# A change to a kernel

A Trainium2 kernel in raw Bass. Each change is traced through the code before it is run; then its result is given, and at the end why.

## The inputs

From the reference program:

~~~python
kernel_name = 'mk_recurrent_d2_jaxref_r8_2ba5a2'
~~~

The reference program's inputs, by name, type and shape:

~~~text
L0_attn_x: float32 [2, 1024, 128]
L0_attn_Wq: float32 [128, 128]
L0_attn_bq: float32 [128]
L0_attn_Wk: float32 [128, 128]
L0_attn_bk: float32 [128]
L0_attn_Wv: float32 [128, 128]
L0_attn_bv: float32 [128]
L0_attn_Wp: float32 [128, 128]
L0_attn_bp: float32 [128]
L0_attn_bias_table: float32 [249, 16]
L0_attn_temperature: float32 [1]
L0_ffn_router_w: float32 [8, 128]
L0_ffn_expert_bias: float32 [8]
L0_ffn_w1: float32 [8, 256, 128]
L0_ffn_w3: float32 [8, 256, 128]
L0_ffn_w2: float32 [8, 128, 256]
L0_ffn_sw1: float32 [2, 256, 128]
L0_ffn_sw3: float32 [2, 256, 128]
L0_ffn_sw2: float32 [2, 128, 256]
L1_attn_W_Q: float32 [128, 128]
L1_attn_W_K: float32 [128, 128]
L1_attn_W_V: float32 [128, 128]
L1_attn_W_O: float32 [128, 128]
L1_ffn_ln1_w: float32 [128]
L1_ffn_ln1_b: float32 [128]
L1_ffn_ln2_w: float32 [128]
L1_ffn_ln2_b: float32 [128]
L1_ffn_smha_sim: float32 [128, 8]
L1_ffn_smha_gates: float32 [8]
L1_ffn_q_proj: float32 [8, 128, 128]
L1_ffn_k_proj: float32 [8, 128, 128]
L1_ffn_v_proj: float32 [8, 128, 128]
L1_ffn_o_proj: float32 [8, 128, 128]
L1_ffn_moe_sim: float32 [128, 8]
L1_ffn_moe_gates: float32 [8]
L1_ffn_w1: float32 [8, 128, 128]
L1_ffn_w2: float32 [8, 128, 128]
~~~

## The kernel

This version passes the check below. Parts that the changes do not touch are left out, as marked.

~~~python
import math
from contextlib import ExitStack
import concourse.bass as bass
from concourse import mybir
F32 = mybir.dt.float32
BF16 = mybir.dt.bfloat16
F32R = mybir.dt.float32r
ALU = mybir.AluOpType
ACT = mybir.ActivationFunctionType
AX = mybir.AxisListType
P = 128
C = 128
BATCH, SEQ = 2, 1024
TOK = BATCH * SEQ
NT = TOK // P
NC = TOK // 512
HEADS, HD = 16, 8
HG = 4
NG = HEADS // HG
GROUPS = BATCH * NG
KT = SEQ // P
PARTS = 3
PAIRS = HG // 2
HALVES = 2 * GROUPS
ROWS = 6 * HD
# ... lines 26 to 32 stand in the diff
FFN_LAG = 3
LEAD_FROM, LEAD_REST = 10, 8
LEAD_SCORES = 2 * (UNITS - LEAD_FROM) + LEAD_REST
SCORES_A_HALF = 26
REL = 249
DREV = 384
NEG = -1.0e30
LN_EPS = 1e-5
class Chain:
    def __init__(self, eng, sem):
        self.eng, self.sem, self.n, self.term = eng, sem, 0, 0
    def link(self, ins):
        self.n += 1
        ins.then_inc(self.sem, 1)
        self.eng.wait_ge(self.sem, self.term + self.n)
    def enter(self, it, per):
        self.start, self.per, self.term = self.n, per, it * per
    def leave(self, iters):
        assert self.n - self.start == self.per, (self.n - self.start, self.per)
        self.n, self.term = self.start + self.per * iters, 0
def t_steps(layer, H):
    h = H % 2
    if layer == 0:
        return [(kt, 0) for kt in range(KT)]
    return [(kt, max(0, kt - 4 * h) * P) for kt in range(4 * h + 4)]
def s_units(layer, H):
    h = H % 2
    out = []
    for q in ((2, 3, 0, 1) if h == 0 else (4, 5, 6, 7)):
        width = SEQ if layer == 0 else (q + 1) * P
        for kh in range(2):
            w = min(512, width - 512 * kh)
            if w > 0:
                out += [("S", H, 2 * pr + hh, q, kh, w) for pr in range(PAIRS) for hh in range(2)]
# ... lines 67 to 81 left out
def stands_before(layer, H, stream, ends):
    if layer == 0:
# ... lines 84 to 86 left out
def s_stream(layer):
    stream, late, ends = [], [], []
    for H in range(HALVES):
        for n, what in enumerate(s_units(layer, H)):
# ... lines 91 to 95 left out
        late += [("K", H, COMBINE_AFTER), ("M", H, MAX_AFTER[layer])]
# ... lines 97 to 101 left out
def two_halves(layer, H):
    return layer == 0 or H % 2 == 1
def cost(what):
    return what[5] + 60 if what[0] == "S" else 200
def s_plan(layer):
    stream, ends = s_stream(layer)
    marks = [min(stands_before(layer, H, stream, ends), len(stream)) if H + 1 < HALVES else len(stream) for H in range(HALVES)]
    plan = []
    for H in range(HALVES):
        part = stream[marks[H]:marks[H + 1] if H + 1 < HALVES else len(stream)]
        steps = t_steps(layer, H)
        t_total, total = sum(512 - off for _, off in steps), sum(cost(x) for x in part)
        here, done, i, t_done = [[] for _ in steps], 0, 0, 512 - steps[0][1]
        for what in part:
            while i < len(steps) - 1 and done * t_total >= total * t_done and not (layer == 0 and second_of_pair(what)):
                i += 1
                t_done += 512 - steps[i][1]
            here[i].append(what)
            done += cost(what)
        if layer == 1 and H == COMB_HALF:
            here[2].append(("C",))
        plan.append(here)
    return stream[:marks[0]], plan
def ring_of(layer):
    first, plan = s_plan(layer)
    place, n = {}, 0
    for what in first + [w for H in plan for step in H for w in step]:
        if what[0] != "K":
            place[what] = n
            n += 1
# ... lines 132 to 138 stand in the diff
VALUES_AT = 6
MULTIPLY = {}
for _n, (_first, _per) in enumerate(((7, 2), (11, 4), (15, 2), (19, 4))):
    for _e in range(EXP):
        MULTIPLY.setdefault(_first + _e // _per, []).append((_n, _e))
SUMS_AT = {12: 0, 14: 1, 20: 2, 22: 3}
STEPS = 23
CHAIN_0 = {"hs": 14, "stats": 15, "sqrt": 15, "norm": 16, "z": 17, "split": 19, "rows": 18, "logits": 19, "gate": 20, "comb": 21}
CHAIN_1 = {"hs": 22, "stats": 23, "sqrt": 23, "norm": 23, "z": 26, "split": 29, "rows": 28, "logits": 30, "gate": 31, "comb": 33}
def turn_places():
    order = []
    def chain(b, plan, n):
        if n == plan["hs"]:
            order.extend([("hs", 2 * b), ("hs", 2 * b + 1)])
        if n == plan["z"]:
            order.extend([("z", 2 * b), ("z", 2 * b + 1)])
        for name in ("rows", "logits", "comb"):
            if n == plan[name]:
                order.append((name, b))
    for i in range(STEPS + 2 * EXP):
        if 2 <= i < TILES + 2:
            order.extend([("P", i - 2, part) for part in range(1 + ((i - 2) % KT >= 4))])
        chain(0, CHAIN_0, i)
        chain(1, CHAIN_1, i)
    return {what: n for n, what in enumerate(order)}
TURN = turn_places()
def block_net(nc, a, out):
    ctx = ExitStack()
    with ctx:
# ... lines 168 to 174 left out
        k_dram = [dram(f"k_dram{l}", (GROUPS * HG, TROWS, SEQ), BF16) for l in range(2)]
# ... lines 176 to 178 left out
        PS = ctx.enter_context(nc.psum_tensor("PS", [P, 8 * 512], F32))
        def bank(n, lo=0, hi=512):
            return PS[:, n * 512 + lo:n * 512 + hi]
        xT = sb("xT", [P, TOK])
# ... lines 183 to 236 left out
        q_at = [[4 * (G % 4) for G in range(GROUPS)], [4 * G for G in range(GROUPS)]]
        k_at = [[48 + 4 * (G % 4) for G in range(GROUPS)], [48, 52, 56, 60, 32, 36, 40, 44]]
        Qs = [[bf(k, 4).rearrange("p (r t) -> p r t", r=PAIRS) for k in q_at[l]] for l in range(2)]
        Ks = [[bf(k, 4).rearrange("p (r t) -> p r t", r=PAIRS) for k in k_at[l]] for l in range(2)]
# ... lines 241 to 244 left out
        Pr = at(80, 16).rearrange("p (s q) -> p s q", s=8)
# ... lines 246 to 248 left out
        xtok = at(32, 8).rearrange("p (t c) -> p t c", t=NT)
# ... lines 250 to 320 left out
        tr_ps, tr_ev = sem("tr_ps"), sem("tr_ev")
# ... lines 322 to 338 left out
        att = [{n: sem(f"{n}{l}") for n in (
            "ld0", "ld1", "ld2", "ld3", "m_ld",
            "ring_full", "ring_free", "st_ps", "e_done", "av_done", "o_ev", "mx_ready", "mp_ready", "v_staged",
            "sum_in", "sum_inv", "sum_out", "rb_in", "r_done", "pj_ps", "pj_ev")}
            for l in range(2)]
        h_ld = [sem(f"h_ld{s}") for s in range(NG)]
        rw_in = [sem(f"rw_in{e}") for e in range(EXP)]
        x_made, x_used, x_ev, vt_ps, vt_ev = (sem(n) for n in ("x_made", "x_used", "x_ev", "vt_ps", "vt_ev"))
        s1_ps, s1_max, s1_exp, s1_p, turn_full, o1_ps, o1_ev = (sem(n) for n in (
            "s1_ps", "s1_max", "s1_exp", "s1_p", "turn_full", "o1_ps", "o1_ev"))
        turn_free = [sem(f"turn_free{n}") for n in range(2)]
        ew_split, ehi_made, elo_made, n2hi_made, n2lo_made, mw_hi, mw_split = (sem(n) for n in (
            "ew_split", "ehi_made", "elo_made", "n2hi_made", "n2lo_made", "mw_hi", "mw_split"))
        ox_made, ox_used, hs_ev = sem("ox_made"), sem("ox_used"), sem("hs_ev")
        i_ps, i_gelu, i_g, i_used, moe_ev = (sem(n) for n in ("i_ps", "i_gelu", "i_g", "i_used", "moe_ev"))
        fin_silu, fin_x, fin_ps, fin_ev, stored = (sem(n) for n in ("fin_silu", "fin_x", "fin_ps", "fin_ev", "stored"))
        FIRST_LOADS, LATE_LOADS = 8, 20
        first_units, unit_plan, place, n_units, ring_bank, ring_before = [], [], [], [], [], []
        for l in range(2):
            first_part, planned = s_plan(l)
            first_units.append(first_part)
            unit_plan.append(planned)
            where, count = ring_of(l)
            place.append(where)
            n_units.append(count)
            banks, before = ring_banks(l, first_part, count)
            ring_bank.append(banks)
# ... lines 366 to 371 stand in the diff
            return 1 <= expert_of(k) <= EXP
        def gated_before(k):
            return k - 2 * NC
        def part_of(k):
            return k % (2 * NC) // 2
        def steps_before(l, H):
            return sum(len(t_steps(l, K)) for K in range(H))
        def last_s(l, H):
            return max(place[l][w] for w in s_units(l, H)) + 1
        def two_before(l, H):
            return sum(1 for K in range(H + 1) if two_halves(l, K))
        def sum_step(l, H):
            return 3 if H % 2 == 0 or l == 0 else 4
        def turn_bank(what, lo=0, hi=512):
            return bank(4 + TURN[what] % 2, lo, hi)
        def wait_turn(eng, what):
            eng.wait_ge(turn_full, TURN[what] + 1)
        def wait_read(eng, what):
            eng.wait_ge(turn_free[TURN[what] % 2], TURN[what] // 2 + 1)
        def read_sem(what):
            return turn_free[TURN[what] % 2]
        def chunk(n):
            return slice(512 * n, 512 * (n + 1))
        def value_bank(b, c):
            return bank((3, 7)[c] if b == 0 else 6 + c)
# ... lines 397 to 405 left out
        def load_group(eng, l, G, pieces=range(4)):
            for piece in pieces:
                hh = piece // 2
                dr, rows, at_ = ((q_dram[l], ROWS, q_at[l]), (k_dram[l], TROWS, k_at[l]))[piece % 2]
                src = bass.AP(tensor=dr.tensor, offset=(G * HG + hh) * rows * SEQ,
                              ap=[[SEQ, rows], [2 * rows * SEQ, PAIRS], [1, SEQ]])
                dst = bf(at_[G], 4)[64 * hh:64 * hh + rows, :].rearrange("p (r t) -> p r t", r=PAIRS)
                eng.dma_start(dst, src).then_inc(att[l][f"ld{G // 2}"], 16)
# ... lines 414 to 416 left out
        def store_qk(eng, l, b):
            eng.wait_ge(split_done, 4 * l + 2 * b + 1)
            for part, row, times in Q_ROWS:
                src = qspb[b][:, part, :] if l else qsp[:, part, b * SEQ:(b + 1) * SEQ]
                for n in range(times):
                    dst = bass.AP(tensor=q_dram[l].tensor, offset=(b * HEADS * ROWS + (row + n) * HD) * SEQ,
# ... lines 423 to 425 left out
            for row, parts in K_ROWS:
                for n in range(parts):
                    dst = bass.AP(tensor=k_dram[l].tensor, offset=(b * HEADS * TROWS + (row + n) * HD) * SEQ,
                                  ap=[[TROWS * SEQ, HEADS], [SEQ, HD], [1, SEQ]])
# ... lines 430 to 433 left out
        def _(sp):
            x_v = a["L0_attn_x"].rearrange("b (t p) c -> p (b t) c", p=P)
            for c in range(NC):
                sp.dma_start(xtok[:, 4 * c:4 * c + 4, :], x_v[:, 4 * c:4 * c + 4, :]).then_inc(x_in[c], 16)
# ... lines 438 to 466 left out
            def load_bias(G):
                for j in range(HG):
                    row = 64 * (j % 2)
                    src = bass.AP(tensor=drev_dram.tensor, offset=(G * HG + j) * 2 * PARTS * DREV,
                                  ap=[[1, 64], [DREV, 2 * PARTS], [1, 256]])
                    sp.dma_start(Hst[G][row:row + 64, j // 2, :, :], src).then_inc(h_ld[G], 16)
            def max_rows(l, H):
                A, G, h = att[l], H // 2, H % 2
# ... lines 475 to 477 left out
                for j in range(HG):
                    row, first = 64 * (j % 2) + ROWS, 12 * (PAIRS * (j % 2) + j // 2)
                    dst = Qs[l][G][row:row + PARTS, j // 2, 512 * h:512 * (h + 1)].rearrange("p (q t) -> p q t", t=P)
# ... lines 481 to 485 left out
            def sums_back(l, H):
                A = att[l]
# ... lines 488 to 494 left out
            def attention_feed(l, then):
                A = att[l]
                for H in range(LAG[l]):
                    max_rows(l, H)
                    if H == 0:
                        then.get(-1, nothing)()
                for H in range(HALVES):
# ... lines 502 to 507 left out
                    then.get(H, nothing)()
                sums_out(l, HALVES - 1)
                sums_back(l, HALVES - 1)
            def nothing():
# ... lines 512 to 527 left out
            def first_feed():
                A = att[0]
                for n, part in enumerate(lead):
# ... lines 531 to 553 left out
            for l in range(2):
                dst = bass.AP(tensor=k_dram[l].tensor, offset=ROWS * SEQ, ap=[[TROWS * SEQ, GROUPS * HG], [SEQ, PARTS], [1, SEQ]])
# ... lines 556 to 593 left out
            def rw_behind(H, *experts):
                sp.wait_ge(att[1]["st_ps"], HG * steps_before(1, H + 1))
# ... lines 596 to 599 left out
            sp.wait_ge(att[1]["st_ps"], HG * steps_before(1, HALVES))
# ... lines 601 to 622 left out
        def _(pool):
# ... lines 624 to 653 left out
            def attention(l):
                A = att[l]
                pool.wait_ge(v_ev, 4 * (l + 1))
                def stage(G):
                    if G >= 2:
                        pool.wait_ge(A["av_done"], steps_before(l, 2 * (G - 1)))
                    src = V[:, G, :, :].rearrange("p k (j c) -> p k j c", j=HG)
                    g.tensor_copy(Vst[:, G % 2, :, :, 0:HD], src).then_inc(A["v_staged"], 1)
# ... lines 662 to 676 left out
                def normalise(H):
                    G, h = H // 2, H % 2
                    pool.wait_ge(A["rb_in"], 16 * (H + 1))
                    g.tensor_tensor(OT[:, G, 512 * h:512 * (h + 1)], Osb[:, h, :], RB[l][:, h, :], ALU.mult).then_inc(A["r_done"], 1)
                stage(0)
                if l == 0:
                    for n, part in enumerate(lead):
# ... lines 684 to 713 left out
            def weights_split(n, half):
                w = fw[:, n * 1024 + 512 * half:n * 1024 + 512 * half + 512]
                hi = w_hi_lo[:, n * 1024 + 512 * half:n * 1024 + 512 * half + 512]
                lo = fw_lo[:, n * 1024 + 512 * half:n * 1024 + 512 * half + 512]
# ... lines 718 to 720 left out
                for k in (0, 256):
                    own.link(g.tensor_copy(hi[:, k:k + 256], w[:, k:k + 256]))
                    g.tensor_tensor(lo[:, k:k + 256], w[:, k:k + 256], hi[:, k:k + 256], ALU.subtract).then_inc(ew_split, 1)
# ... lines 724 to 759 left out
        def _(act):
            s = nc.scalar
            def copies(first, dst, count_from):
                for c in range(NC):
                    act.wait_ge(tr_ps, count_from + c + 1)
                    s.activation(dst(c), bank(first + c), ACT.Copy).then_inc(tr_ev, 1)
# ... lines 766 to 778 left out
            def gate_exps(n):
                act.wait_ge(gx_ready, n)
                gated = gate_bufs(n - 1)[3]
                s.activation(gated[:, :, :], gated[:, :, :], ACT.Exp).then_inc(ge_ready, 1)
            def attention(l, loads):
                A = att[l]
                def evac(H):
                    act.wait_ge(A["av_done"], steps_before(l, H + 1))
                    if H >= 2:
                        act.wait_ge(A["r_done"], H - 1)
                    s.activation(Osb[:, H % 2, :], bank(7), ACT.Copy).then_inc(A["o_ev"], 1)
                m = 0
                if -1 in loads:
                    loads[-1]()
                if l == 0:
                    for k in range(2, UNITS):
                        gate_half(k)
                    act.wait_ge(y_done, UNITS)
                    for c in range(NC):
                        s.activation(n1T[:, chunk(c)], bank(4 + c), ACT.Silu).then_inc(y_ev, 1)
                for H in range(HALVES):
                    if H in loads:
                        loads[H]()
                    for i, (kt, off) in enumerate(t_steps(l, H)):
                        n = steps_before(l, H) + i
                        if l == 0 and H == HALVES - 1 and i == 6:
                            batch_root(0)
                        if n >= 2:
                            act.wait_ge(A["av_done"], n - 1)
# ... lines 808 to 814 stand in the diff
                        if l == 1 and H == GATE_HALF + 2 and i == 1:
                            gate_exps(2)
                        if l == 1 and (H, i) in TAIL[:EXP]:
                            upper_part(TAIL.index((H, i)))
                evac(HALVES - 1)
            def upper_part(x):
                act.wait_ge(x_made, x + 1)
                wait_unit_used(act, x)
                s.activation(unit_x(x)[0], Xe[x % 2], ACT.Copy).then_inc(ehi_made, 1)
            def root_var(n):
                act.wait_ge(var_ready, n)
                s.activation(small[:, 2, :], small[:, 1, :], ACT.Sqrt).then_inc(rstd_ready, 1)
            def batch_root(b):
                part = slice(KT * b, KT * (b + 1))
                act.wait_ge(var_ready, 2 + b)
                s.activation(small[:, 2, part], small[:, 1, part], ACT.Sqrt).then_inc(rstd_ready, 1)
            def root_squares(n):
                act.wait_ge(ss_ready, n)
                s.activation(gl[:, n, 128:152], gl[:, n, 128:152], ACT.Sqrt).then_inc(norm_ready, 1)
            def weights_hi(q):
                act.wait_ge(w13_in[q % 2], 16 * (q // 2 + 1))
                if q >= 2:
                    act.wait_ge(h3_ps, 2 * NC * (q - 1))
                s.activation(w_r[:, q % 2, 0, :], w13[:, q % 2, :], ACT.Copy).then_inc(whi_made, 1)
            def gate_half(k):
# ... lines 840 to 847 left out
            copies(4, lambda c: xT[:, 512 * c:512 * (c + 1)], 0)
# ... lines 849 to 864 left out
            s.activation(gl[:, 0, 0:2 * EXP], erow[:, 1:3, :].rearrange("p a e -> p (a e)"), ACT.Exp, scale=-1.0).then_inc(gate_exp, 1)
            def next_group(l, G, pieces=range(4)):
                if G % 2 and pieces[0] == 0:
                    act.wait_ge(att[l][f"ld{G // 2}"], 64)
                load_group(act, l, G, pieces)
# ... lines 870 to 886 left out
            for c in range(NC):
                act.wait_ge(tr_ps, 16 + c + 1)
                s.activation(n1T[:, 512 * c:512 * (c + 1)], bank(4 + c), ACT.Identity, bias=ln_b[0], scale=ln_w[0]).then_inc(tr_ev, 1)
            act.wait_ge(tr_ev, 20)
# ... lines 891 to 902 left out
            def last_rows():
                act.wait_ge(comb_stored, 32)
                act.wait_ge(att[1]["st_ps"], HG * steps_before(1, HALVES - 2))
# ... lines 906 to 908 left out
            def piece_and(G, pieces, n, name):
                next_group(1, G, pieces)
# ... lines 911 to 973 left out
            for i in range(STEPS):
# ... lines 975 to 978 left out
                if i < TILES:
# ... lines 980 to 984 left out
                    s.activation(P1[i % 2][:, 0:w], PS[:, 1024 * (i % 2):1024 * (i % 2) + w], ACT.Exp,
# ... lines 986 to 999 left out
            for b in range(BATCH):
                for u in range(2 * EXP):
                    U = 16 * b + u
                    if b == 0:
                        chain(1, CHAIN_1, STEPS + u)
                    act.wait_ge(i_ps, U + 1)
                    if U < 4:
                        act.wait_ge(ox_made, 4 * EXP)
                    else:
                        act.wait_ge(i_g, U - 3)
                    s.activation(ga[:, U % 4, :], bank(U % 4), ACT.Gelu).then_inc(i_gelu, 1)
# ... lines 1011 to 1016 left out
        @block.vector
        def _(dve):
            own = Chain(dve, dve_own)
            v = nc.vector
            mean, var, rs, dd = small[:, 0, :], small[:, 1, :], small[:, 2, :], small[:, 3, :]
            def layer_norm(n, src, dst, ready=None):
                for t in range(NT):
                    if ready and t % 4 == 0:
                        ready(t // 4)
                    ins = v.bn_stats(stats[:, t, :], src[:, t, :])
                own.link(ins)
                own.link(v.tensor_tensor(dd, stats[:, :, 1], stats[:, :, 4], ALU.add))
                own.link(v.tensor_scalar(mean, dd, 0.5, None, ALU.mult))
                own.link(v.tensor_tensor(dd, stats[:, :, 1], stats[:, :, 4], ALU.subtract))
                own.link(v.scalar_tensor_tensor(dd, dd, 0.25, dd, ALU.mult, ALU.mult))
                own.link(v.tensor_tensor(var, stats[:, :, 2], stats[:, :, 5], ALU.add))
                own.link(v.scalar_tensor_tensor(var, var, 1.0 / C, dd, ALU.mult, ALU.add))
                v.tensor_scalar(var, var, LN_EPS, None, ALU.add).then_inc(var_ready, 1)
                dve.wait_ge(rstd_ready, n)
                own.link(v.reciprocal(rs, rs))
                for t in range(NT):
                    ins = v.tensor_scalar(dst[:, t, :], src[:, t, :], mean[:, t:t + 1], rs[:, t:t + 1], ALU.subtract, ALU.mult)
                    if t % 4 == 3:
                        ins.then_inc(z_ready, 1)
            def batch_norm(b, st):
                part = slice(KT * b, KT * (b + 1))
# ... lines 1043 to 1049 stand in the diff
                own.link(ins)
                own.link(v.tensor_tensor(d_, st[:, :, 1], st[:, :, 4], ALU.add))
                own.link(v.tensor_scalar(m_, d_, 0.5, None, ALU.mult))
                own.link(v.tensor_tensor(d_, st[:, :, 1], st[:, :, 4], ALU.subtract))
                own.link(v.scalar_tensor_tensor(d_, d_, 0.25, d_, ALU.mult, ALU.mult))
                own.link(v.tensor_tensor(v_, st[:, :, 2], st[:, :, 5], ALU.add))
                own.link(v.scalar_tensor_tensor(v_, v_, 1.0 / C, d_, ALU.mult, ALU.add))
                v.tensor_scalar(v_, v_, LN_EPS, None, ALU.add).then_inc(var_ready, 1)
                dve.wait_ge(rstd_ready, 2 + b)
                own.link(v.reciprocal(r_, r_))
                for t in range(KT * b, KT * (b + 1)):
                    ins = v.tensor_scalar(ztok[:, t, :], xtok[:, t, :], small[:, 0, t:t + 1], small[:, 2, t:t + 1], ALU.subtract, ALU.mult)
                    if t % 4 == 3:
                        ins.then_inc(z_ready, 1)
            def split_rest(l, b):
                part = slice(b * SEQ, (b + 1) * SEQ)
                pairs = ((q32b[b], qspb[b]), (k32b[b], kspb[b])) if l else (
                    (q32[:, part], qsp[:, :, part]), (k32[:, part], ksp[:, :, part]))
                for n, (src, dst) in enumerate(pairs):
                    dve.wait_ge(hi_done, 4 * l + 2 * b + n + 1)
                    v.tensor_tensor(src, src, dst[:, 0, :], ALU.subtract).then_inc(rest_done, 1)
                for n, (src, dst) in enumerate(pairs):
                    dve.wait_ge(mid_done, 4 * l + 2 * b + n + 1)
                    v.tensor_tensor(dst[:, 2, :], src, dst[:, 1, :], ALU.subtract).then_inc(split_done, 1)
            def tokens(n):
                return slice(0, NT) if n < 2 else slice(KT * (n - 2), KT * (n - 1))
# ... lines 1076 to 1207 left out
            def unit(x, end):
# ... lines 1209 to 1216 left out
                if x >= 1 and x != EXP or x == end:
                    hi, lo = unit_x(x - 1)
                    dve.wait_ge(ehi_made, x)
                    v.tensor_tensor(lo, Xe[(x - 1) % 2], hi, ALU.subtract).then_inc(elo_made, 1)
            def attention(l):
                A = att[l]
                def sequence(units):
                    for what in units:
# ... lines 1225 to 1231 left out
                        U = place[l][what]
                        dve.wait_ge(A["ring_full"], U + 1)
                        if what[0] == "S":
                            _, H, j, q, kh, w = what
                            n = 8 * (j % 2) + 4 * (j // 2) + q % 4
                            v.reduce_max(mx[:, H % 2, kh, n:n + 1], bank(ring_bank[l][U], 0, w), axis=AX.X, negate=True).then_inc(A["ring_free"], 1)
                        elif what[0] == "M":
# ... lines 1239 to 1241 left out
                            v.tensor_copy(mrow[:, H % 2, :], bank(ring_bank[l][U], 0, P)[0:48, :]).then_inc(A["ring_free"], 1)
                        else:
                            v.tensor_copy(combT[:, :], bank(ring_bank[l][U], 0, P)).then_inc(A["ring_free"], 1)
# ... lines 1245 to 1250 left out
                if l == 0:
                    for n, part in enumerate(lead):
# ... lines 1253 to 1279 left out
            layer_norm(1, xtok, ztok, x_ready)
# ... lines 1281 to 1334 left out
            def projected(c):
# ... lines 1336 to 1339 left out
                v.tensor_tensor(xT[:, part], xT[:, part], n1T[:, part], ALU.add).then_inc(att[0]["pj_ev"], 1)
            def normalised(b):
                for c in (2 * b, 2 * b + 1):
                    dve.wait_ge(tr_ps, 10 + 4 * b + c % 2 + 1)
                    v.tensor_copy(xnT[:, 512 * c:512 * (c + 1)], bank((0, 4)[b] + c % 2)).then_inc(tr_ev, 1)
# ... lines 1345 to 1419 left out
            for b in range(BATCH):
                for u in range(2 * EXP):
                    U, e, c = 16 * b + u, u // 2, u % 2
                    if b == 0:
                        chain(1, CHAIN_1, STEPS + u)
                    dve.wait_ge(i_gelu, U + 1)
                    if U >= 4:
                        dve.wait_ge(i_used, U - 3)
                    dve.wait_ge(rw_in[e], (48 if e >= 6 else 32) + 16 * b)
                    v.tensor_tensor(gg[:, U % 4, :], ga[:, U % 4, :], rwb[e][:, chunk(2 * b + c)], ALU.mult).then_inc(i_g, 1)
# ... lines 1430 to 1432 left out
            for c in range(NC):
# ... lines 1434 to 1436 left out
                v.tensor_tensor(hsT[:, part], hsT[:, part], xT[:, part], ALU.add).then_inc(fin_x, 1)
        @block.tensor
        def _(pe):
            def mm(out_, lhsT, rhs, start=True, stop=True):
                return nc.tensor.matmul(out_, lhsT, rhs, start=start, stop=stop)
            def split_mm(out_, w, x, start=True, stop=True):
                mm(out_, w[0], x[0], start=start, stop=False)
                mm(out_, w[0], x[1], start=False, stop=False)
                return mm(out_, w[1], x[0], start=False, stop=stop)
            def transposes(src, first, ready, chunks=range(NC)):
                for c in chunks:
                    ready(c)
                    for k in range(4):
                        ins = nc.tensor.transpose(bank(first + c, P * k, P * (k + 1)), src(4 * c + k), ident[:, :])
                    ins.then_inc(tr_ps, 1)
            def project_qk(l, q_first, k_first, ready):
                for b in range(BATCH):
                    for w, first, done in ((wq, q_first, q_ps), (wk, k_first, k_ps)):
                        for c in (2 * b, 2 * b + 1):
                            ready(c)
                            mm(bank(first + c), w[:, l, :], xnT[:, 512 * c:512 * (c + 1)]).then_inc(done, 1)
            def project_v(l, first, ready):
                for c in range(NC):
                    ready(c)
                    for k in range(4):
                        t = 4 * c + k
                        ins = mm(bank(first + c, P * k, P * (k + 1)), xnT[:, t * P:(t + 1) * P], wv[:, l, :])
# ... lines 1464 to 1467 left out
            def gate_rows(n, srcT, b_rows, b_out):
# ... lines 1469 to 1471 left out
                for c in range(NC):
                    part = slice(512 * c, 512 * (c + 1))
                    dst = PS[32 * c:32 * (c + 1), 512 * b_rows:512 * (b_rows + 1)]
                    ins = mm(dst, router[:, n, :], srcT[:, part], stop=not n)
                    if n:
                        ins = mm(dst, sum_col[:, :], sq[:, part], start=False)
                ins.then_inc(rows_ps, 1)
                if n:
                    pe.wait_ge(setup_done, 2)
                    mm(bank(5, 0, EXP), ones[:, :], simsq[:, n - 1, :])
# ... lines 1482 to 1485 left out
            def attention(l):
                A = att[l]
                def flip_of(row, half):
                    return (flip, flip_sw)[(half + row // 64) % 2][row:row + 64, :]
                def s_adds(what, dst):
                    _, H, j, q, kh, w = what
                    G, pr, row = H // 2, j // 2, 64 * (j % 2)
                    if l == 0 and q < 2 and kh == 1:
                        h0 = 256 if q == 0 else 384
                        pieces = []
                        for part in range(PARTS):
                            for half in range(2):
                                rows = slice(64 - 64 * half, P - 64 * half) if (part, half) != (PARTS - 1, 1) else slice(0, P)
                                pieces.append((dst[rows, h0:512], flip_of(row, half)[:, rows], Hst[G % NG][row:row + 64, pr, PARTS * half + part, 0:512 - h0]))
                        return pieces
                    if l == 1 and q // 4 == kh:
                        return [(dst[:, w - P:w], m_[row:row + 64, :], o_[row:row + 64, :])
                                for m_, o_ in zip(*((mask_kq, mask_kq_sw), (identb, identb_sw)) if row == 0 else
                                                  ((mask_kq_sw, mask_kq), (identb_sw, identb)))]
                    return []
                def s_main(what, dst, alone):
                    _, H, j, q, kh, w = what
                    G, pr, row = H // 2, j // 2, 64 * (j % 2)
                    return mm(dst, Qs[l][G][row:row + ROWS, pr, q * P:(q + 1) * P], Ks[l][G][row:row + ROWS, pr, 512 * kh:512 * kh + w], stop=alone)
                def add_in_turn(adds, done):
                    for n in range(len(adds[0])):
                        for dst, weights, moving in (adds[0][n], adds[1][n]):
                            ins = mm(dst, weights, moving, start=False, stop=n == len(adds[0]) - 1)
                            if n == len(adds[0]) - 1:
                                ins.then_inc(done, 1)
                def wait_ring(U):
                    if ring_before[l][U] is not None:
                        pe.wait_ge(A["ring_free"], ring_before[l][U] + 1)
                def ring_unit(what):
                    if what[0] == "K":
                        return
                    U = place[l][what]
# ... lines 1523 to 1534 left out
                    if what[0] == "S":
                        dst = bank(ring_bank[l][U], 0, what[5])
                        adds = s_adds(what, dst)
                        if l == 1 or not adds:
                            wait_ring(U)
                            ins = s_main(what, dst, not adds)
                            for n, (dst, weights, moving) in enumerate(adds):
                                ins = mm(dst, weights, moving, start=False, stop=n == len(adds) - 1)
                            ins.then_inc(A["ring_full"], 1)
                        elif first_of_pair(what):
                            other = what[:2] + (what[2] + 1,) + what[3:]
                            assert place[l][other] == U + 1
                            dst2 = bank(ring_bank[l][U + 1], 0, what[5])
                            wait_ring(U)
                            s_main(what, dst, False)
                            wait_ring(U + 1)
                            s_main(other, dst2, False)
                            add_in_turn((adds, s_adds(other, dst2)), A["ring_full"])
                        return
                    wait_ring(U)
                    if what[0] == "M":
                        mm(bank(ring_bank[l][U], 0, P)[0:48, :], mparts[:, what[1] % 2, :], identb[:, :]).then_inc(A["ring_full"], 1)
                    else:
                        nc.tensor.transpose(bank(ring_bank[l][U], 0, P), gate_bufs(1)[4][:, :, :].rearrange("p e t -> p (e t)"),
                                            ident[:, :]).then_inc(A["ring_full"], 1)
                def st_adds(H, i, j, dst):
                    kt, off = t_steps(l, H)[i]
                    G, h, pr, row = H // 2, H % 2, j // 2, 64 * (j % 2)
                    wide = range(1 if kt == KT - 2 else 2) if l == 0 and h == 0 and kt >= KT - 2 else ()
                    if wide:
                        pieces = []
                        for q in wide:
                            x0 = P * (len(wide) - 1 - q)
                            for part in range(PARTS):
                                for half in range(2):
                                    cols = slice(64 - 64 * half, P - 64 * half)
                                    pieces.append((dst[:, q * P + cols.start:q * P + cols.stop],
                                                   Hst[G % NG][row:row + 64, pr, PARTS * half + part, x0:x0 + P], flip_of(row, half)[:, cols]))
                        return pieces
                    if l == 1 and kt * P == 512 * h + off:
                        return [(dst[:, 0:P], o_[row:row + 64, :], m_[row:row + 64, :])
                                for o_, m_ in zip(*((identb, identb_sw), (mask_kq, mask_kq_sw)) if row == 0 else
                                                  ((identb_sw, identb), (mask_kq_sw, mask_kq)))]
                    return []
                def st_main(H, i, j, alone):
# ... lines 1580 to 1593 stand in the diff
                            ins = mm(dst, weights, moving, start=False, stop=n == len(adds) - 1)
                        ins.then_inc(A["st_ps"], 1)
# ... lines 1596 to 1602 stand in the diff
                    G = H // 2
                    n = steps_before(l, H) + i
                    pe.wait_ge(A["e_done"], HG * (n + 1))
                    if i == 0:
                        pe.wait_ge(A["v_staged"], G + 1)
                        if H:
                            pe.wait_ge(A["o_ev"], H)
                    for j in range(HG):
                        ins = mm(PS[32 * j:32 * (j + 1), 7 * 512 + off:8 * 512], Vst[:, G % 2, kt, j, :],
                                 Pr[:, (HG * n + j) % 8, 0:512 - off], start=i == 0, stop=i == len(steps) - 1)
                    ins.then_inc(A["av_done"], 1)
                if l == 0:
                    for n, part in enumerate(lead):
                        if n == 4:
                            comb_T(0, 1)
                        if n == LEAD_FROM:
                            pe.wait_ge(cb_ev, 1)
                        if n < UNITS:
                            gate_product(n)
                        for what in part:
                            ring_unit(what)
                        if n < UNITS:
                            linear_product(n)
                        if FFN_LAG <= n < UNITS + FFN_LAG:
                            down_product(n - FFN_LAG)
                    pe.wait_ge(y_ev, NC)
                else:
# ... lines 1630 to 1632 left out
                    pe.wait_ge(tr_ev, 20)
# ... lines 1634 to 1641 left out
                        todo = unit_plan[l][H][i]
                        n = len(todo)
                        for j in range(HG):
                            st_step(H, i, j)
                            if j == 2 and before:
                                av_step(*before)
                            for what in todo[n * j // HG:n * (j + 1) // HG]:
                                ring_unit(what)
                            if l == 1 and (H, i) in TAIL[2:EXP + 2] and j != 2:
                                expert_unit(TAIL.index((H, i)) - 2, {0: (0,), 1: (1,), 3: (2,)}[j])
                        before = (H, i)
                        if l == 0 and H == HALVES - 1:
                            first_projection(i)
                av_step(*before)
                pe.wait_ge(A["ring_free"], n_units[l])
            def first_projection(i):
                if i == 0:
                    pe.wait_ge(att[0]["ring_free"], n_units[0])
                    pe.wait_ge(att[0]["r_done"], HALVES // 2)
                if i < 4:
                    c = i // 2
                    for g in (2 * (i % 2), 2 * (i % 2) + 1):
                        ins = mm(bank(c), wo[:, 0, g, :], OT[:, g, 512 * c:512 * (c + 1)], start=g == 0, stop=g == NG - 1)
                    if i % 2:
                        ins.then_inc(att[0]["pj_ps"], 1)
                if i in (3, 4):
# ... lines 1668 to 1674 stand in the diff
                for w, first, done in ((wq, (4, 0)[b], q_ps), (wk, (6, 2)[b], k_ps)):
                    for c in range(2):
                        mm(bank(first + c), w[:, 1, :], xnT[:, 1024 * b + 512 * c:1024 * b + 512 * (c + 1)]).then_inc(done, 1)
            def token_values(b):
                for c in range(2):
                    for k in range(4):
                        t = KT * b + 4 * c + k
                        ins = mm(bank((0, 6)[b] + c, P * k, P * (k + 1)), xnT[:, t * P:(t + 1) * P], wv[:, 1, :])
                    ins.then_inc(v_ps, 1)
            def expert_unit(x, projections=range(3)):
                n, e = x // EXP, x % EXP
                if 0 in projections:
                    if x == 0:
                        pe.wait_ge(ew_split, 12)
                        pe.wait_ge(att[1]["ring_free"], n_units[1])
                    pe.wait_ge(elo_made, x + 1)
                for p in projections:
                    ins = split_mm(bank(4 * (n % 2) + p), [w_e_hi[p][:, e, :], w_e_lo[p][:, e, :]], unit_x(x),
                                   start=e == 0, stop=e == EXP - 1)
                if 2 in projections:
                    ins.then_inc(x_used, 1)
            def project_out(l, c, dst):
                pe.wait_ge(att[l]["r_done"], 15 if l == 0 else (8, 8, 15, 16)[c])
                if l == 0 and c == 3:
                    pe.wait_ge(last_norm, 1)
                for g in range(NG):
                    ins = mm(dst, wo[:, l, g, :], OT[:, (c // 2) * NG + g, 512 * (c % 2):512 * (c % 2 + 1)],
# ... lines 1702 to 1704 left out
            transposes(lambda t: xtok[:, t, :], 4, lambda c: pe.wait_ge(x_in[c], 16))
            transposes(lambda t: ztok[:, t, :], 0, lambda c: pe.wait_ge(z_ready, c + 1))
            pe.wait_ge(w_in, 16 * FIRST_LOADS)
            project_qk(0, 4, 0, lambda c: pe.wait_ge(tr_ev, 4 + c + 1))
# ... lines 1709 to 1728 left out
            def down_product(k):
# ... lines 1730 to 1736 left out
                mm(bank(4 + part_of(k)), w2[:, e % 4, columns(k, 0)], fu[:, k % 4, :], start=e == 0 and k % 2 == 0,
# ... lines 1738 to 1742 left out
            pe.wait_ge(tr_ev, 10)
            pe.wait_ge(const_done, 2)
            mm(bank(3), sum_rows[:, :], Osb[:, 1, :]).then_inc(last_sums, 1)
            project_out(0, 2, bank(2))
            pe.wait_ge(tr_ev, 12)
            pe.wait_ge(att[0]["e_done"], HG * steps_before(0, HALVES))
# ... lines 1749 to 1755 left out
            pe.wait_ge(tr_ev, 16)
# ... lines 1757 to 1769 left out
            for x in range(EXP, NC * EXP):
                if x == EXP:
# ... lines 1772 to 1774 left out
                    pe.wait_ge(att[1]["e_done"], HG * steps_before(1, HALVES))
# ... lines 1776 to 1793 left out
            def scores(i):
# ... lines 1795 to 1798 left out
                lo = 1024 * (i % 2)
                for k0 in range(0, w, 512):
                    k1 = min(w, k0 + 512)
                    ins = mm(PS[:, lo + k0:lo + k1], qT[b][:, qt * P:(qt + 1) * P], kT[b][:, k0:k1], stop=k1 != w)
                ins = mm(PS[:, lo + w - P:lo + w], identb[:, :], mask_qk[:, :], start=False)
# ... lines 1804 to 1814 left out
            def attended(n):
# ... lines 1816 to 1824 left out
                for kt in range(4 * half + 4):
                    off = max(0, kt - 4 * half) * P
                    ins = mm(bank(6, off, 512), vtok[b][:, kt, :], PT[half][:, kt, off:512], start=kt == 0, stop=kt == 4 * half + 3)
                ins.then_inc(o1_ps, 1)
            def second_chain(b, plan, n):
# ... lines 1830 to 1844 left out
                if n == plan["rows"]:
# ... lines 1846 to 1849 left out
                    for c in (2 * b, 2 * b + 1):
                        dst = PS[32 * c:32 * (c + 1), 512 * b0:512 * (b0 + 1)]
                        mm(dst, router[:, 2, :], xnT[:, chunk(c)], stop=False)
                        ins = mm(dst, sum_col[:, :], zz2[b][:, chunk(c % 2)], start=False)
                    ins.then_inc(turn_full, 1)
                if n == plan["logits"]:
# ... lines 1856 to 1861 left out
                    mm(turn_bank(what, free, free + EXP), ones[:, :], simsq[:, 1, :]).then_inc(turn_full, 1)
# ... lines 1863 to 1869 left out
            for i in range(STEPS):
# ... lines 1871 to 1878 left out
                for n, e in MULTIPLY.get(i - 1, ()):
# ... lines 1880 to 1883 left out
                    mm(bank(7), fwo[:, e, :], Xo[:, x % 4, :], start=e == 0, stop=e == EXP - 1).then_inc(ox_used, 1)
# ... lines 1885 to 1891 left out
            for b in range(BATCH):
                pe.wait_ge(n2lo_made, 2 * (b + 1))
                for u in range(2 * EXP + MOE_LAG):
                    if u < 2 * EXP:
                        U, e, c = 16 * b + u, u // 2, u % 2
                        if U >= 4:
                            pe.wait_ge(i_gelu, U - 3)
                        split_mm(bank(U % 4), [w_e_hi[4][:, e, :], w_e_lo[4][:, e, :]],
# ... lines 1900 to 1902 left out
                    if u >= MOE_LAG:
# ... lines 1904 to 1908 left out
                        mm(bank(6 + c), fw2[:, e, :], gg[:, D % 4, :], start=e == 0, stop=e == EXP - 1).then_inc(i_used, 1)
# ... lines 1910 to 1945 left out
~~~

## The check

Each version is built for the chip and then run in the instruction-level simulator with its race detector on. The run must end, and the outputs must be finite and agree with the reference within bounds. A version can fail by a data race, a semaphore race, a deadlock, NaN or inf, wrong values, a read of memory that it has not written, or a refusal by the build. The simulator fills memory that was never written with NaN and refuses most reads of bytes that still belong to an earlier tile. The race detector takes semaphore waits and drains, with what follows from them, as order. Queue order serves between TensorE's matmuls and transposes, except in the row-tile case below; on another engine it does not order a compute instruction's write after an earlier compute instruction's read, whatever the distance. It also counts as data races, when nothing orders them, two engines on one PSUM bank and 32-partition quadrant, reads included; two matmuls from different row tiles of one tiling mode into one bank and quadrant; and two Pool instructions in which different Q7 cores both read or both write the same 16 partitions, the cores being counted from each operand's start partition. A wait on an engine's compute instruction covers its earlier compute instructions. Most reads of SBUF or PSUM bytes last written under another tensor's name are refused, padding included.

## Change 1, to the kernel above

~~~diff
--- before.py
+++ after.py
@@ -26,7 +26,8 @@
 TROWS = ROWS + PARTS
 Q_ROWS = ((0, 0, 3), (1, 3, 2), (2, 5, 1))
 K_ROWS = ((0, 3), (3, 2), (5, 1))
-RING, LEAD_RING = 4, 2
+RINGS, LEAD_RING = (3, 4), 2
+ST_BANKS = (4, 3)
 EXP = 8
 FFN_SEQ = EXP + 2
 UNITS = 2 * FFN_SEQ * NC
@@ -132,7 +133,7 @@
     return place, n
 def ring_banks(layer, first, count):
     lead = sum(what[0] != "K" for what in first) if layer == 0 else 0
-    banks = [U % (LEAD_RING if U < lead else RING) for U in range(count)]
+    banks = [U % (LEAD_RING if U < lead else RINGS[layer]) for U in range(count)]
     before = [max((V for V in range(U) if banks[V] == banks[U]), default=None) for U in range(count)]
     return banks, before
 TILES = BATCH * KT
@@ -366,6 +367,10 @@
             ring_before.append(before)
         lead = lead_parts(first_units[0])
         assert len(lead) == UNITS + LEAD_REST // 2 and all(len(part) > 0 for part in lead[LEAD_FROM:])
+        def row_bank(c):
+            return (2, 1, 2, 3)[c]
+        def st_bank(l, m, lo=0, hi=512):
+            return bank(7 - ST_BANKS[l] + m % ST_BANKS[l], lo, hi)
         def expert_of(k):
             return k // (2 * NC)
         def routed(k):
@@ -808,7 +813,7 @@
                         for j in range(HG):
                             act.wait_ge(A["st_ps"], m + 1)
                             w = 512 - off
-                            s.activation(Pr[:, m % 8, 0:w], bank(4 + m % 3, 0, w), ACT.Exp).then_inc(A["e_done"], 1)
+                            s.activation(Pr[:, m % 8, 0:w], st_bank(l, m, 0, w), ACT.Exp).then_inc(A["e_done"], 1)
                             m += 1
                         if H >= 1 and i == 0:
                             evac(H - 1)
@@ -1043,7 +1048,7 @@
                 m_, v_, r_, d_ = small[:, 0, part], small[:, 1, part], small[:, 2, part], small[:, 3, part]
                 for c in (2 * b, 2 * b + 1):
                     dve.wait_ge(tr_ps, 8 + 4 * b + c % 2 + 1)
-                    v.tensor_copy(xtok[:, 4 * c:4 * c + 4, :].rearrange("p t c -> p (t c)"), bank(2 + c % 2)).then_inc(tr_ev, 1)
+                    v.tensor_copy(xtok[:, 4 * c:4 * c + 4, :].rearrange("p t c -> p (t c)"), bank(row_bank(c))).then_inc(tr_ev, 1)
                     dve.wait_ge(tr_ev, 8 + 4 * b + c % 2 + 1)
                     for t in range(4 * c, 4 * c + 4):
                         ins = v.bn_stats(st[:, t - KT * b, :], xtok[:, t, :])
@@ -1580,14 +1585,14 @@
                     kt, off = t_steps(l, H)[i]
                     G, pr, row = H // 2, j // 2, 64 * (j % 2)
                     m = HG * (steps_before(l, H) + i) + j
-                    if m >= 3:
-                        pe.wait_ge(A["e_done"], m - 2)
+                    if m >= ST_BANKS[l]:
+                        pe.wait_ge(A["e_done"], m - ST_BANKS[l] + 1)
                     q0 = 512 * (H % 2) + off
-                    return mm(bank(4 + m % 3, 0, 512 - off), Ks[l][G][row:row + TROWS, pr, kt * P:(kt + 1) * P],
+                    return mm(st_bank(l, m, 0, 512 - off), Ks[l][G][row:row + TROWS, pr, kt * P:(kt + 1) * P],
                               Qs[l][G][row:row + TROWS, pr, q0:q0 + 512 - off], stop=alone)
                 def st_step(H, i, j):
                     m = HG * (steps_before(l, H) + i) + j
-                    adds = st_adds(H, i, j, bank(4 + m % 3))
+                    adds = st_adds(H, i, j, st_bank(l, m))
                     if l == 1 or not adds:
                         ins = st_main(H, i, j, not adds)
                         for n, (dst, weights, moving) in enumerate(adds):
@@ -1596,7 +1601,7 @@
                     elif j % 2 == 0:
                         st_main(H, i, j, False)
                         st_main(H, i, j + 1, False)
-                        add_in_turn((adds, st_adds(H, i, j + 1, bank(4 + (m + 1) % 3))), A["st_ps"])
+                        add_in_turn((adds, st_adds(H, i, j + 1, st_bank(l, m + 1))), A["st_ps"])
                 def av_step(H, i):
                     steps = t_steps(l, H)
                     kt, off = steps[i]
@@ -1668,7 +1673,7 @@
                     token_rows(i - 3)
             def token_rows(c):
                 pe.wait_ge(att[0]["pj_ev"], c + 1)
-                transposes(lambda t: xT[:, t * P:(t + 1) * P], 2 - 2 * (c // 2), nothing, (c,))
+                transposes(lambda t: xT[:, t * P:(t + 1) * P], row_bank(c) - c, nothing, (c,))
             def nothing(c):
                 pass
             def queries_keys(b):
~~~

### Trace

1. The hunks, in order.
 - `RING` 4 becomes `RINGS = (3, 4)`, and `ST_BANKS = (4, 3)` is new.
 - `ring_banks`: the modulus is per layer.
 - New `row_bank(c)` gives 2, 1, 2, 3. New `st_bank(l, m)` gives 3 + m%4 in layer 0 and 4 + m%3 in layer 1.
 - ACT exp reads `st_bank`.
 - `batch_norm` copies from `row_bank(c)` (was 2, 3, 2, 3).
 - PE `st_main`, `st_step` and the paired adds use `st_bank`; the wait is `m - ST_BANKS[l] + 1`.
 - `token_rows` passes `row_bank(c) - c`.

2. Bank map. Layer 0: the ring after the lead is on 0, 1, 2, the transposed scores on 3, 4, 5, 6, the output on 7. These are disjoint and fill eight banks. Layer 1: ring 0 to 3, scores 4 to 6, output 7, as before. `bank(7 - 4 + 3)` is bank 6, inside the 8 * 512 columns of `PS`. `st_bank` is defined in `block_net` before the engine blocks and calls `bank`, so both ACT and PE resolve it.

3. Score reuse in layer 0. m = 0..3 take banks 3, 4, 5, 6 with no `e_done` wait. m = 4 returns to bank 3 and waits `e_done >= 1`, the exp of m = 0. m = 5 waits 2. For m = 50 (bank 5) the wait is 47, which covers the exp of m = 46, the prior user of bank 5. In a pair, `st_main(j)` and `st_main(j + 1)` take adjacent residues, hence different banks. Both mains are issued before the adds, and each waits only on exps at least three earlier than the pair's second member. Those have finished adds, so no cycle forms. ACT waits `st_ps >= m + 1` and reads `st_bank(l, m, 0, w)`, the same function. Layer 1 has `m >= 3` and `m - 2`, the old numbers.

4. Does `Pr` get overrun now that PE runs further ahead? ACT is the writer, slot m % 8, behind `act.wait_ge(A["av_done"], n - 1)`; that is untouched by how far PE leads.

5. Who held bank 3 before m = 0 of layer 0? In the lead, ring units use banks 0 and 1, `down_product` uses 4 to 7, and the gate and linear products' banks are in left-out lines. PE passes `pe.wait_ge(y_ev, NC)` before the first `st_step`. `y_ev` comes from ACT after `y_done` reaches `UNITS`, and each down product consumes `fu`, made from the gate and linear results, so their reads precede it. ACT's reads of banks 4 to 7 are the `y_ev` instructions themselves. Banks 2 and 3 were entered at this same point by the former ring, without any `ring_free` wait; `y_ev` is what covers them.

6. Ring with three banks. `before` is computed as the latest V below U with the same bank, from the actual list, so the wait `ring_free >= V + 1` follows any mapping. Past the lead, U = 200 takes bank 2 and waits for 197, giving 198. DVE reads in place order, one increment per unit. A pair at U, U+1 holds different residues mod 3, so `wait_ring(U + 1)` refers to U - 2 and not to the unfinished U.

7. Suspicion: at the boundary the moduli change from 2 to 3, and formerly 2 and 4 kept parity. If a pair straddled it, U % 2 could equal (U + 1) % 3, and `wait_ring(U + 1)` would wait for a unit whose adds are not issued. `LEAD_SCORES` is 2 * 70 + 8 = 148, and `lead_parts` must yield 84 parts. Pairs with adds exist only for q < 2, kh = 1, in even halves: positions 20 to 23 and 28 to 31 of the 32 units. If 148 counts stream entries, they are four halves (128) plus at most 20 units of half 4, fewer if M and K entries are counted. The cut then falls at or before position 20, which is the start of a pair. `stands_before` is partly left out, but the printed numbers show no straddle.

8. Row tiles in the ring. S units three apart with no M unit between them differ in head parity, hence rows 0 and 64 into the same bank. Queue order would not serve there. However `wait_ring` waits for DVE's read, which waited `ring_full` of the earlier unit, so a semaphore path orders the two. For the scores, m and m + 4 have the same row anyway, with `e_done` between.

9. Could a shallower ring deadlock? PE waits on `ring_free` only for units already filled. DVE's other waits in `sequence` are left out in part; the sum of a half is placed at step 3 or 4, while its last `av_step` is issued in step 0 of the next half after j = 2. That lies before the later step's units, so the missing slot does not withhold it.

10. End of layer 0. At i = 0 of the last half, `first_projection` waits `ring_free >= n_units[0]`, so banks 0 to 2 are drained. The projections go to banks 0 (i = 0, 1) and 1 (i = 2, 3). At i = 3 `token_rows(0)` writes bank 2. At i = 4 `token_rows(1)` has first = 1 - 1 = 0 and writes bank 0 + 1 = 1. Scores continue on 3 to 6, so the old bank 3 would have clashed; the new one does not.

11. Is bank 1 free at i = 4? It holds the projection of c = 1. `pe.wait_ge(att[0]["pj_ev"], c + 1)` is 2 here, raised by DVE's add into `xT` after the projected value was taken, so the read is over.

12. The reader agrees: `batch_norm(0)` copies `bank(row_bank(0))` = 2 at `tr_ps` 9 and `bank(1)` at `tr_ps` 10. For c = 2, 3 the transposes have first = 0 and write banks 2, 3, matched by `row_bank`. The normalised transposes of batch 0 go to banks 0 and 1 (`normalised` reads `bank((0, 4)[b] + c % 2)`). They transpose `ztok`, produced by DVE after both copies, so bank 1 has been read by then. The transposes' own lines are left out, but their data cannot exist sooner.

13. Bank 3 after the attention: `mm(bank(3), sum_rows[:, :], Osb[:, 1, :])`. Previously `tr_ev >= 10` released bank 3 from the token rows. Now its last user is the score exp on ACT. Does anything order that? The operand `Osb[:, 1, :]` is written by `evac(HALVES - 1)`, ACT's instruction after the last exp. The wait for it is in a left-out line, but the read of `Osb` needs one, and a wait on that ACT copy covers the earlier exps. `project_out(0, 2, bank(2))` follows `tr_ev >= 10`, which covers the bank 2 copy. Banks 4 and up still follow `e_done` for all steps.

14. PSUM limits: each score is at most 512 fp32, one bank, and the Trainium skill puts the limit there. No new operand reaches GpSimd or DMA.

15. Weighing: every moved access has a releasing wait. The riskiest is the `last_sums` matmul in bank 3, closed by its dependence on `Osb`, with the bank 1 token rows next, closed by `pj_ev`. Left-out users of bank 3 during layer 0's main loop remain the residual risk. The forecast is a pass.

Verdict before the run: it passes the check (chance of passing: 86 in 100).

### Result

The version passed the check. It also gave the right result on a Trainium2 chip.

## Why change 1 passed

A near version failed with a data race:

~~~text
PsumBankConflict: PSUM bank conflict (core 0): PE WRITE(PS) and the earlier Activation READ(PS) both use PSUM bank 3, partitions 0-31, and nothing orders them: the earlier instruction is Activation instruction #650 and engine PE is only synchronized with Activation instructions through #649.
Prior Instruction I-2853 : ACT Activation wait:S[st_ps0]>=497 out=[dt.float32@arena_set+20480:[[36864, 128], [1, 512]]] in=[dt.float32@PS_set+1536:[[4096, 128], [1, 512]], 0, 1, 0] func=ActivationFunctionType.Exp  update:S[e_done0]++1
[cut]
~~~

From that version to this one:

~~~diff
--- before.py
+++ after.py
@@ -368,4 +368,6 @@
         lead = lead_parts(first_units[0])
         assert len(lead) == UNITS + LEAD_REST // 2 and all(len(part) > 0 for part in lead[LEAD_FROM:])
+        def row_bank(c):
+            return (2, 1, 2, 3)[c]
         def st_bank(l, m, lo=0, hi=512):
             return bank(7 - ST_BANKS[l] + m % ST_BANKS[l], lo, hi)
@@ -1047,5 +1049,5 @@
                 for c in (2 * b, 2 * b + 1):
                     dve.wait_ge(tr_ps, 8 + 4 * b + c % 2 + 1)
-                    v.tensor_copy(xtok[:, 4 * c:4 * c + 4, :].rearrange("p t c -> p (t c)"), bank(2 + c % 2)).then_inc(tr_ev, 1)
+                    v.tensor_copy(xtok[:, 4 * c:4 * c + 4, :].rearrange("p t c -> p (t c)"), bank(row_bank(c))).then_inc(tr_ev, 1)
                     dve.wait_ge(tr_ev, 8 + 4 * b + c % 2 + 1)
                     for t in range(4 * c, 4 * c + 4):
@@ -1672,5 +1674,5 @@
             def token_rows(c):
                 pe.wait_ge(att[0]["pj_ev"], c + 1)
-                transposes(lambda t: xT[:, t * P:(t + 1) * P], 2 - 2 * (c // 2), nothing, (c,))
+                transposes(lambda t: xT[:, t * P:(t + 1) * P], row_bank(c) - c, nothing, (c,))
             def nothing(c):
                 pass
~~~

The weakest place is `token_rows(1)`. It runs in `first_projection(4)`, while layer 0's scores are still in flight in banks 3 to 6. `row_bank(c) - c` gives first bank 0 for c = 1, so the transposes write bank 1, whose projection `pe.wait_ge(att[0]["pj_ev"], c + 1)` releases. DVE copies from the same function, `bank(row_bank(c))`.

The near version kept `2 - 2 * (c // 2)`, hence bank 3 for c = 1. Its message names an Activation read of `PS_set+1536`; 1536 / 512 is bank 3. The wait `st_ps0 >= 497` means m = 496, and `st_bank(0, 496)` is bank 3 + 0. That is step 124: half 15, i = 4, j = 0. The PE write is likely `token_rows(1)`. By then the `av_step` of i = 3 has waited for `e_done` 4 * 124 = 496, which covers m = 495, likely #649, and leaves #650 open.

The deciding rule is in the message, and the Trainium skill's PSUM page agrees: a TensorE write and a ScalarE read in one bank and quadrant must be ordered. On a chip that page gives `PSUM_COLLISION`; the near version there is not run.

The trace in hindsight. The forecast was right. Step 10 decided it: "the old bank 3 would have clashed" is what the near version's run shows.

Step 13 looked to a left-out wait on `Osb`, though a printed line closes it: the final `av_step` waits for `e_done` 4 * 128 = 512, every layer 0 exp. Step 15 ranks `last_sums` above the bank 1 token rows, yet the near failure lay in the token rows.

Steps 5 (gate and linear banks), 7 (`stands_before`, `lead_parts`), 9, 11 (the read of the projected bank before `pj_ev`) and 12 (the `ztok` transposes) rested partly on left-out lines. The pass settles these doubts for the simulator, and the correct chip run shows no wrong result there.

To carry over. When a rotating PSUM buffer gains a bank, list every other user of that bank while the rotation still runs, the tail work issued inside its last trips included, and move the writer and the reader of each together.
